# A change to a kernel

A Trainium2 kernel in raw Bass. Each change is traced through the code before it is run; then its result is given, and at the end why.

## The inputs

From the reference program:

~~~python
kernel_name = 'mk_gnn_preln_d4_gnn_r32_6f862b'
~~~

The reference program's inputs, by name, type and shape:

~~~text
x: float32 [3125, 256]
src: int32 [50000]
dst: int32 [50000]
edge_type_2: int32 [50000]
edge_type_8: int32 [50000]
L0_gnn_Wp1: float32 [256, 256]
L0_gnn_bp1: float32 [256]
L0_gnn_Wm1: float32 [256, 512]
L0_gnn_bm1: float32 [256]
L0_gnn_Wm2: float32 [256, 512]
L0_gnn_bm2: float32 [256]
L0_gnn_Wm3: float32 [256, 512]
L0_gnn_bm3: float32 [256]
L0_gnn_ln2_g: float32 [256]
L0_gnn_ln2_b: float32 [256]
L0_gnn_ln3_g: float32 [256]
L0_gnn_ln3_b: float32 [256]
L1_gnn_w_in: float32 [256, 256]
L1_gnn_b_in: float32 [256]
L1_gnn_wq: float32 [3, 256, 256]
L1_gnn_wk: float32 [3, 256, 256]
L1_gnn_wv: float32 [3, 256, 256]
L1_gnn_wp: float32 [3, 256, 256]
L1_gnn_bp: float32 [3, 256]
L2_gnn_W_rel: float32 [2, 256, 256]
L2_gnn_b_rel: float32 [2, 256]
L2_gnn_W_ih: float32 [1024, 256]
L2_gnn_b_ih: float32 [1024]
L2_gnn_b_hh: float32 [1024]
L2_gnn_W1: float32 [128, 256]
L2_gnn_b1: float32 [128]
L2_gnn_W2: float32 [128, 128]
L2_gnn_b2: float32 [128]
L2_gnn_W3: float32 [256, 128]
L2_gnn_b3: float32 [256]
L3_gnn_weight: float32 [8, 256, 256]
L3_gnn_sl_w: float32 [256, 256]
L3_gnn_sl_b: float32 [256]
~~~

## The kernel

This version passes the check below. Parts that the changes do not touch are left out, as marked.

~~~python
from contextlib import ExitStack
import concourse.bass as bass
from concourse import mybir
F32 = mybir.dt.float32
BF16 = mybir.dt.bfloat16
I32 = mybir.dt.int32
ALU = mybir.AluOpType
ACT = mybir.ActivationFunctionType
AX_X = mybir.AxisListType.X
P = 128
N = 3125
E = 50000
D = 256
K2 = D // P
TILES = -(-E // P)
BLOCKS = -(-N // P)
NODES = BLOCKS * P
RING = 16
OHS = 8
STEPS = -(-(TILES + BLOCKS - 1) // 32) * 32
# ... lines 21 to 26 stand in the diff
CHUNKS = SPAD // P
assert TILES <= SPAD and STEPS <= SPAD
CHUNK = 16
NCHUNK = STEPS // CHUNK
AHEAD = 48
LAG = 32
WHOLE = TILES + LAG + 1
# ... lines 34 to 36 left out
TRS = 5
PARTS = BLOCKS // TRS
ROW = D + 1
# ... lines 40 to 44 left out
REL2, REL8 = 2, 8
WIDES = 4
GATE_GROUPS = [[0]] + [[1 + 4 * q + k for k in range(4)] for q in range((BLOCKS - 1) // 4)]
GROUPS = [
# ... lines 49 to 51 left out
    [("typ", 2, REL8 * 256), ("self", 2, 256)],
# ... lines 53 to 55 left out
BIASES = ["br_0", "br_1", "bi", "bg", "bo", "hi", "hg", "ho", "b1", "b2"]
ROWS = ["bp1", "bm1", "bm2", "bm3", "ln2_g", "ln2_b", "ln3_g", "ln3_b", "b_in", "bp_0", "bp_1", "bp_2", "br_0", "br_1", "b3", "slb"]
def plan():
    s = [("start",), ("embed",), ("runs", "max", 1), ("runs", "max", 2), ("runs", "max", 3)]
    for layer in range(LAYERS):
        s += [("project", layer), ("attention", layer)]
    s += [("relate",), ("runs", "rel"), ("runs", "typ")]
    return s
def made(s):
    each = {"embed": {"turned": 1, "mm": 1, "centred": 1, "bn": 1, "rows": 1},
            "project": {"turned": 1, "mm": 1, "out": 1},
            "attention": {"turned": 1, "mm": 1, "out": 1, "rows": 1},
            "relate": {"turned2": 1, "centred": 1, "bn": 1}}
    each = dict(each.get(s[0], {}))
    if s[0] == "runs":
        each = {1: {"turned": 1, "mm": 2, "out": 1, "rows": 1},
                2: {"turned": 1, "turned2": 1, "mm": 2, "out": 2, "bn": 1, "rows": 1},
                3: {"turned": 1, "turned2": 2, "mm": 2, "out": 2, "bn": 1, "centred": 1, "rows": 1},
                "rel": {"turned": 1, "turned2": 1, "bn": 1, "centred": 1},
                "typ": {"mm": 1, "out": 1, "rows": 1}}[s[2] if s[1] == "max" else s[1]]
# ... lines 76 to 82 stand in the diff
            return ctx.enter_context(nc.sbuf_tensor(name, shape, dt))
        def sem(name):
            return ctx.enter_context(nc.semaphore(name))
        X = sb("X", [P, BLOCKS, D])
        HC = sb("HC", [P, 2 * K2 * NODES])
        flatH = HC[:, 0:K2 * NODES]
        flatC = HC[:, K2 * NODES:]
        H = flatH.rearrange("p (b d) -> p b d", d=D)
        H_cols = flatH.rearrange("p (c n) -> p c n", c=K2)
        B_cols = sb("B", [P, K2, NODES])
        flatB = B_cols[:].rearrange("p c n -> p (c n)")
        B = flatB.rearrange("p (b d) -> p b d", d=D)
        AM = sb("AM", [P, BLOCKS * ROW + BLOCKS * P])
        A = AM[:, 0:BLOCKS * D].rearrange("p (b d) -> p b d", d=D)
        A2 = HC[:, 2 * K2 * NODES - BLOCKS * ROW:].rearrange("p (b r) -> p b r", r=ROW)
        G = AM[:, 0:3 * BLOCKS * D // 2].bitcast(BF16).rearrange("p (b s d) -> p b s d", s=3, d=D)
        flatX = X[:].rearrange("p b d -> p (b d)")
        W = sb("W", [P, max(sum(k * m for _, k, m in g) for g in GROUPS)])
        Wfold = sb("Wfold", [P, 2, K2, D])
        bias = sb("bias", [P, len(BIASES), K2])
# ... lines 103 to 131 left out
        means = sb("means", [P, 2, BLOCKS, 2])
        spread_of = sb("spread_of", [P, 2, BLOCKS])
        scale_of = sb("scale_of", [P, 2, BLOCKS])
        iota_row = sb("iota_row", [P, P])
        tri = sb("tri", [P, P])
        idx_src = sb("idx_src", [P, SPAD], I32)
# ... lines 138 to 144 stand in the diff
        first_at = sb("first_at", [P, 1], I32)
        rdeg = sb("rdeg", [P, BLOCKS])
        score = sb("score", [P, 2, CHUNK])
        wcol = sb("wcol", [P, 2, CHUNK])
        fcol = sb("fcol", [P, 2, CHUNK])
        blk = sb("blk", [1, SPAD], I32)
# ... lines 151 to 156 left out
        edge_int = AM[:, 11 * SPAD:15 * SPAD].bitcast(I32).rearrange("p (a c e) -> p a c e", a=4, e=P)
        scratch = AM[:, 16 * SPAD:17 * SPAD]
        counts = AM[:, 17 * SPAD:17 * SPAD + 32]
        small = AM[:, 17 * SPAD + 32:17 * SPAD + 224].rearrange("p (j b) -> p j b", b=32)
        bound = AM[:, 17 * SPAD + 224:17 * SPAD + 224 + BLOCKS + 1]
        ge2 = AM[:, 17 * SPAD + 256:17 * SPAD + 256 + BLOCKS]
        bound_i = AM[:, 17 * SPAD + 288:17 * SPAD + 288 + 2 * (BLOCKS + 1)].bitcast(I32).rearrange("p (a b) -> p a b", a=2)
        where = AM[:, 17 * SPAD + 352:17 * SPAD + 352 + 2 * CHUNKS].rearrange("p (a c) -> p a c", a=2)
        has_col = AM[:, 17 * SPAD + 368:17 * SPAD + 368 + CHUNKS]
        first_loc = AM[:, 17 * SPAD + 376:17 * SPAD + 376 + CHUNKS]
        rows4 = ring[:].rearrange("p (c a e) -> p c a e", c=CHUNKS, a=4)
        attr = AM[:, 0:4 * SPAD].rearrange("p (a s) -> p a s", a=4)
        diag = AM[:, 4 * SPAD:6 * SPAD].rearrange("p (a s) -> p a s", a=2)
        row128 = AM[:, 6 * SPAD:7 * SPAD]
        pick = AM[:, 7 * SPAD:11 * SPAD].rearrange("p (c s) -> p c s", c=CHUNKS)
        run_dst = AM[:, 11 * SPAD:11 * SPAD + TILES].bitcast(I32)
        run_hi = AM[:, 12 * SPAD:12 * SPAD + 4 * TURNS]
        run_lo = AM[:, 13 * SPAD:13 * SPAD + 4 * TURNS]
        lo_hot = AM[:, 14 * SPAD:15 * SPAD].bitcast(BF16).rearrange("p (h k e) -> p h k e", h=2, k=4)
        hi_hot = AM[:, 15 * SPAD:15 * SPAD + 128].bitcast(BF16).rearrange("p (h k e) -> p h k e", h=2, k=4)
        nodes = AM[:, 15 * SPAD + 128:15 * SPAD + 448].rearrange("p (j b) -> p j b", b=32)
        far_row = AM[:, 16 * SPAD:16 * SPAD + P]
        node_ge = AM[:, 16 * SPAD + P:16 * SPAD + 2 * P]
        span_diag = AM[:, 16 * SPAD + 2 * P:16 * SPAD + 3 * P]
        first_rst = AM[:, 17 * SPAD:17 * SPAD + TILES]
        first_ge = AM[:, 18 * SPAD:18 * SPAD + TILES]
        first_col = AM[:, 18 * SPAD + 400:18 * SPAD + 402]
        quads = ring[:].rearrange("p (g k e) -> p g k e", g=4, k=4)
        load_int = ring[:, 0:4 * TILES].bitcast(I32).rearrange("p (a j) -> p a j", a=4)
        load_f = ring[:, 4 * TILES:5 * TILES]
        zero_row = work[0:1, 2304:2304 + D]
        tail_scan = work[:, 0:2 * (P + 1)].rearrange("p (c e) -> p c e", c=K2)
        first_row = work[:, 512:512 + D]
# ... lines 190 to 195 stand in the diff
            return slice(b * P, (b + 1) * P)
        in_cols = flatC[:, 0:TRS * D].rearrange("p (k d) -> p k d", d=D)
        rel_nodes = AM[:, 0:3 * D].rearrange("p (k d) -> p k d", d=D)
        rel_cols = AM[:, 3 * D:6 * D].rearrange("p (k d) -> p k d", d=D)
        rel_mid = AM[:, 6 * D:12 * D].rearrange("p (k m e) -> p k m e", k=3, e=P)
        rel_rows = AM[:, 12 * D:32 * D].rearrange("p (t k r d) -> p t k r d", t=2, k=TRS, r=REL2)
        sums = AM[:, 0:2048].rearrange("p (h c e) -> p h c e", h=2, c=K2)
        gate = {g: AM[:, 2048 + 1024 * i:3072 + 1024 * i].rearrange("p (c e) -> p c e", c=K2) for i, g in enumerate(("i", "g", "o"))}
        mid1 = AM[:, 5120:5632]
        mid2 = AM[:, 5632:6144]
        gate_nodes = AM[:, 6144:6912].rearrange("p (k d) -> p k d", d=D)
        def wide(k):
            return flatC[:, k * REL8 * D:(k + 1) * REL8 * D] if k < 3 else AM[:, 6912:6912 + REL8 * D]
# ... lines 209 to 214 left out
        for i, g in enumerate(GROUPS):
# ... lines 216 to 222 left out
        def bias_of(name, c):
            return bias[:, BIASES.index(name), c:c + 1]
        def row_of(name):
            return bias_rows[ROWS.index(name)]
# ... lines 227 to 229 left out
        loaded = sem("loaded")
        x_in = [sem(f"x_in{k}") for k in range(PARTS)]
# ... lines 232 to 258 left out
        rel_tabled = [sem(f"rel_tabled{k}") for k in range(2)]
# ... lines 260 to 269 left out
        wide_out = sem("wide_out")
        wided = [sem(f"wided{k}") for k in range(WIDES)]
        pooled = sem("pooled")
        written = [sem(f"written{q}") for q in range(TEAMS)]
        tails_turned = sem("tails_turned")
        tails_run = sem("tails_run")
# ... lines 276 to 285 stand in the diff
        hist_made = sem("hist_made")
        hist_done = sem("hist_done")
        prep_dve = sem("prep_dve")
        prep_pe = sem("prep_pe")
        high_made = sem("high_made")
        mid_made = sem("mid_made")
# ... lines 292 to 317 left out
        stored = sem("stored")
        block = ctx.enter_context(nc.Block())
        def before(n, kinds):
            return sum(1 for s in PLAN[:n] if s[0] in kinds)
        def past(n, what):
            return sum(made(s).get(what, 0) for s in PLAN[:n])
# ... lines 324 to 334 stand in the diff
        def drained(n, q):
            return before(n, ("runs",)) * len(range(q, TURNS, TEAMS))
        def begin(eng, n):
            eng.wait_ge(stage_done, n)
        def loads(s):
            return {"embed": 1, "project": 2, "relate": 5}[s[0]] + (s[1] if s[0] == "project" else 0) if s[0] != "runs" else \
                (1 if s[1] == "max" else 8)
        def weights_in(eng, n):
            eng.wait_ge(weighted, 16 * loads(PLAN[n]))
        def bias_rows_in(eng, count):
# ... lines 345 to 350 stand in the diff
                skip_runtime_bounds_check_because="the table is cut to the last block")[1]
            return regs
        @block.gpsimd
        def _(pool):
            pool.memset(ones[:], 1.0)
            pool.memset(epsc[:], EPS)
# ... lines 357 to 373 left out
            for n, s in enumerate(PLAN):
                if s[0] == "attention":
                    layer = s[1]
                    pool.wait_ge(tabled, 16 * PARTS * tables(n))
                    for t in range(STEPS):
# ... lines 379 to 382 left out
                        pool.indirect_dma_start(
                            held(t)[:, 0:D], None, table,
                            bass.IndirectOffsetOnAxis(ap=idx_src[:, t:t + 1], axis=0)).then_inc(landed[t % AHEAD], 16)
                elif s[0] == "runs":
                    src = {"max": table, "rel": table_rel, "typ": table_typ}[s[1]]
                    m = before(n, ("runs",))
                    if s[1] == "max":
                        pool.wait_ge(tabled, 16 * PARTS * tables(n))
                        pool.wait_ge(loaded, 16 * 6)
                    elif s[1] == "rel":
                        pool.wait_ge(rel_tabled[0], 16 * REL2 * 3)
                        pool.wait_ge(rel_tabled[1], 16 * REL2 * 2)
                    else:
                        begin(pool, n)
                        for k in range(WIDES):
                            pool.wait_ge(wided[k], 16 * len(range(k, BLOCKS, WIDES)))
                    for j in range(TILES):
                        k, g = j % SLOTS, j // 4
# ... lines 401 to 407 stand in the diff
                            bass.IndirectOffsetOnAxis(ap=run_idx[s[1]][:, j:j + 1], axis=0)).then_inc(landed[k], 16)
                    for q in range(TEAMS):
                        pool.wait_ge(written[q], 16 * (drained(n, q) + len(range(q, TURNS, TEAMS))))
                    pool.wait_ge(ends_known, 1)
                    pool.indirect_dma_start(
                        first_row, None, prefix[0:TILES * P], bass.IndirectOffsetOnAxis(ap=first_at[:, 0:1], axis=0)).then_inc(first_in, 16)
# ... lines 414 to 416 left out
                    for b in range(BLOCKS):
                        pool.indirect_dma_start(
                            B[:, b, :], None, prefix,
                            bass.IndirectOffsetOnAxis(ap=end_at[:, b:b + 1], axis=0)).then_inc(landed[b], 16)
        @block.sync
        def _(sp):
            def load(group, to, which=0):
                width = sum(k * m for _, k, m in GROUPS[group])
                sp.dma_start(to[:, 0:width], weights[group][which]).then_inc(weighted, 16)
            def load_row(name, k):
                sp.dma_start(brow[:, k, :], row_of(name)).then_inc(brow_in, 16)
            def write_table(n, rows):
                to = table.rearrange("(b p) d -> p b d", p=P)
                for i in range(PARTS):
                    sp.wait_ge(rows_made, past(n, "rows") + TRS * (i + 1))
                    sp.dma_start(to[:, TRS * i:TRS * (i + 1), :], rows[:, TRS * i:TRS * (i + 1), :]).then_inc(tabled, 16)
                    if PLAN[n] == ("runs", "max", 3):
                        sp.dma_start(stash[:, TRS * i:TRS * (i + 1), :], X[:, TRS * i:TRS * (i + 1), :]).then_inc(stashed, 16)
            for n, s in enumerate(PLAN):
                if s[0] == "start":
                    sp.dma_start(X[:, 0:TRS, :], xN[:, 0:TRS, :]).then_inc(x_in[0], 16)
# ... lines 438 to 440 left out
                    for k in range(1, PARTS):
                        sp.dma_start(X[:, TRS * k:TRS * (k + 1), :], xN[:, TRS * k:TRS * (k + 1), :]).then_inc(x_in[k], 16)
                    for a, part_in in enumerate((load_int[:, 0], load_int[:, 1], run_idx["max"][:], load_int[:, 2], load_int[:, 3])):
                        sp.dma_start(part_in, runs[a]).then_inc(loaded, 16)
                    sp.dma_start(bias[:], biases).then_inc(loaded, 16)
                    sp.wait_ge(rows_ready, 1)
                    sp.dma_start(prefix[TILES * P + P:TILES * P + P + 1], zero_row).then_inc(stored, 16)
                elif s[0] == "embed":
                    write_table(n, A)
                elif s[0] == "runs":
                    begin(sp, n)
                    m = before(n, ("runs",))
                    if m == 0:
                        sp.wait_ge(tabled, 16 * PARTS)
                        sp.wait_ge(stored, 16)
                        sp.dma_start(run_dst, runs[0]).then_inc(edges_in, 16)
                    elif m == 1:
                        for k, name in ((0, "bm2"), (2, "ln2_g"), (3, "ln2_b")):
                            load_row(name, k)
                    elif m == 2:
# ... lines 461 to 463 left out
                    elif s[1] == "rel":
                        load_row("b3", 0)
                        load(3, W[:])
                        load(4, ring[:])
                        load(5, Wfold[:].rearrange("p f c d -> p (f c d)"))
                    else:
# ... lines 470 to 480 stand in the diff
                            sp.wait_ge(hist_done, TURNS)
                            for a in range(4):
                                sp.dma_start(edge_int[:, a], edges[a].rearrange("(c p e) -> p c e", c=CHUNKS, e=P)).then_inc(edges_in, 16)
                        rows = flatC[:, g % TEAMS * 4 * D:(g % TEAMS * 4 + size) * D].rearrange("p (j d) -> p j d", d=D)
                        sp.wait_ge(pooled, m * TILES + 4 * g + size)
                        sp.dma_start(grid[:, 4 * g:4 * g + size, :], rows).then_inc(written[g % TEAMS], 16)
                    sp.wait_ge(fix_made, m + 1)
                    sp.dma_start(prefix[TILES * P:TILES * P + P], fixed_row).then_inc(fixed, 16)
                    if m == 0:
                        sp.wait_ge(rows_ready, 2)
                        sp.dma_start(step_rows.rearrange("(c q) a e -> q c a e", q=P), rows4).then_inc(stored, 16)
                    if s[1] == "max":
                        write_table(n, B if s[2] == 3 else A)
                    elif s[1] == "rel":
                        to = table_typ.rearrange("(b p r) d -> b p (r d)", p=P, r=REL8)
                        for b in range(BLOCKS):
                            sp.wait_ge(wide_out, 4 * (b + 1))
                            sp.dma_start(to[b], wide(b % WIDES)).then_inc(wided[b % WIDES], 16)
                    else:
                        for i in range(PARTS):
                            sp.wait_ge(rows_made, past(n, "rows") + TRS * (i + 1))
                            sp.dma_start(out[:, TRS * i:TRS * (i + 1), :], X[:, TRS * i:TRS * (i + 1), :]).then_inc(stored, 16)
                        sp.wait_ge(stored, 16 * (2 + PARTS))
                elif s[0] == "project":
                    begin(sp, n)
# ... lines 506 to 514 left out
                elif s[0] == "attention":
                    begin(sp, n)
                    sp.wait_ge(stored, 32)
                    chunks = before(n, ("attention",)) * NCHUNK
                    for c in range(NCHUNK):
                        if c >= 2:
                            sp.wait_ge(weights_turned, chunks + c - 1)
                        sp.dma_start(row_in[:, c % 2], step_rows[c * CHUNK:(c + 1) * CHUNK]).then_inc(rows_in[c % 2], 16)
                    if s[1] < LAYERS - 1:
                        write_table(n, B)
                    else:
                        sp.wait_ge(attended, LAYERS * STEPS)
                        for k in range(PARTS):
                            sp.dma_start(X[:, TRS * k:TRS * (k + 1), :], stash[:, TRS * k:TRS * (k + 1), :]).then_inc(x_in[k], 16)
                elif s[0] == "relate":
                    begin(sp, n)
                    for i in range(PARTS):
                        sp.wait_ge(rel_made, TRS * (i + 1))
                        for r in range(REL2):
                            to = table_rel[r * NODES:(r + 1) * NODES, :].rearrange("(b p) d -> p b d", p=P)
                            sp.dma_start(to[:, TRS * i:TRS * (i + 1), :], rel_rows[:, i % 2, :, r, :]).then_inc(rel_tabled[i % 2], 16)
        @block.scalar
        def _(act):
            def root(n, b, second=False):
                if second:
                    act.wait_ge(bn2_made, b + 1)
                    nc.scalar.activation(spread_of[:, 1, b:b + 1], means[:, 1, b, 1:2], ACT.Sqrt, bias=epsc[:]).then_inc(root2_made, 1)
                else:
                    act.wait_ge(bn_made, past(n, "bn") + b + 1)
                    nc.scalar.activation(spread_of[:, 0, b:b + 1], means[:, 0, b, 1:2], ACT.Sqrt, bias=epsc[:]).then_inc(root_made, 1)
            for n, s in enumerate(PLAN):
                t0, u0, m0, r0, o0 = past(n, "turned"), past(n, "turned2"), past(n, "mm"), past(n, "rows"), past(n, "out")
                if s[0] == "embed":
                    begin(act, n)
# ... lines 549 to 561 left out
                elif s[0] == "runs" and s[1] == "max":
                    begin(act, n)
# ... lines 564 to 596 left out
                elif s[0] == "project":
                    p0 = s[1] * BLOCKS
                    act.wait_ge(fold_made, s[1] + 1)
                    for f in range(2):
                        for c in range(K2):
                            last = nc.scalar.activation(Wfold[:, f, c, :], PS[:, 2 * f + c, 0:D], ACT.Copy,
                                                        scale=float(D) ** -0.5 if f == 0 else 1.0)
# ... lines 604 to 622 left out
                elif s[0] == "attention":
                    begin(act, n)
# ... lines 625 to 665 left out
                elif s[0] == "relate":
                    begin(act, n)
# ... lines 668 to 672 left out
                    def hide(b):
# ... lines 674 to 676 left out
                        for k in range(REL2 * K2):
                            last = nc.scalar.activation(rel_mid[:, b % 3, k, :], PS[:, 2, k * P:(k + 1) * P], ACT.Relu,
                                                        bias=bias_of(f"br_{k // K2}", k % K2))
                        last.then_inc(hidden, 1)
                    def clip_rel(b):
                        act.wait_ge(second_out, b + 1)
                        rows = rel_rows[:, b // TRS % 2, b % TRS]
                        nc.scalar.activation(rows, rows, ACT.Relu).then_inc(rel_made, 1)
# ... lines 685 to 689 left out
                        if 0 <= i - 5 < BLOCKS:
                            hide(i - 5)
                        if 0 <= i - 8 < BLOCKS:
                            clip_rel(i - 8)
                    act.wait_ge(rel_made, BLOCKS)
# ... lines 695 to 700 stand in the diff
                        act.wait_ge(turned, t0 + b + 1)
                        if q >= 2:
                            act.wait_ge(gate_done, 6 * (q - 1))
                        at = (b - GATE_GROUPS[q][0]) * P
                        nc.scalar.activation(sums[:, q % 2, :, at:at + P], halves(PS[:, 4, 0:D]), ACT.Copy).then_inc(spread, 1)
                    def gate_act(q, m):
# ... lines 707 to 711 left out
                        nc.scalar.activation(gate[name][:, c, 0:w], PS[:, m % 2, 0:w], fn, bias=bias_of("b" + name, c)).then_inc(gate_out, 1)
# ... lines 713 to 716 left out
                    def chain(q, k):
# ... lines 718 to 721 left out
                        nc.scalar.activation((mid1, mid2)[k][:, 0:w], PS[:, 2, 0:w], ACT.Relu, bias=bias_of(("b1", "b2")[k], 0)).then_inc(chain_out, 1)
# ... lines 723 to 725 left out
                    def widen(b, part):
                        m = 4 * b + part
                        act.wait_ge(wide_done, m + 1)
                        if part == 0 and b >= WIDES:
                            act.wait_ge(wided[b % WIDES], 16 * (b // WIDES))
                        nc.scalar.activation(wide(b % WIDES)[:, part * 512:(part + 1) * 512], PS[:, 6 + m % 2, :], ACT.Copy).then_inc(wide_out, 1)
# ... lines 732 to 751 left out
                    for q in range(groups):
# ... lines 753 to 756 left out
                        for k in range(4):
# ... lines 758 to 766 left out
                            if k == 2:
                                if q + 2 < groups:
                                    for m in range(4):
                                        gate_act(q + 2, m)
                                for b in after:
                                    root(n, b)
                                if q + 2 < groups:
                                    for m in range(4, 6):
                                        gate_act(q + 2, m)
# ... lines 776 to 781 stand in the diff
            def turn(bank, rows):
                for c in range(K2):
                    last = nc.tensor.transpose(PS[:, bank, c * P:(c + 1) * P], rows[:, c * P:(c + 1) * P], ident[:])
                return last
            def dense(bank, lhs, weight, begun=False):
                for c in range(len(lhs)):
# ... lines 788 to 791 left out
            for n, s in enumerate(PLAN):
                t0, u0, m0, c0, o0, r0 = (past(n, what) for what in ("turned", "turned2", "mm", "centred", "out", "rows"))
                if s[0] == "embed":
                    begin(pe, n)
# ... lines 796 to 812 left out
                elif s[0] == "project":
                    begin(pe, n)
                    weights_in(pe, n)
                    for f, (a, b) in enumerate((("wq", "wk"), ("wv", "wp"))):
# ... lines 817 to 835 left out
                elif s[0] == "runs":
                    begin(pe, n)
                    m = before(n, ("runs",))
# ... lines 839 to 874 left out
                    if s[1] == "max":
                        wide_w = wview[f"Wm{s[2]}"]
                        def pick_rows(c):
                            x = picks_before(n) + c
                            if c >= 2:
                                pe.wait_ge(pooled, m * TILES + PICKED[c - 2] + 1)
                            for g in range(QUADS):
                                pe.wait_ge(quad_made, QUADS * x + g + 1)
                                for b in range(4 * g, min(4 * g + 4, BLOCKS)):
                                    last = nc.tensor.matmul(PS[:, (2, 5)[c % 2], 0:D], quads[:, (QUADS * x + g) % 4, b % 4, :], A[:, b, :],
                                                            start=(b == 0), stop=(b == BLOCKS - 1))
                                last.then_inc(picked if g == QUADS - 1 else quad_used, 1)
                        pick_now = 0
                        for i in range(BLOCKS + 1):
                            while pick_now < len(picked_in(s)) and 4 * (s[2] - 1) * (i - 1) + 3 > PICKED[pick_now] - 12:
# ... lines 890 to 911 left out
                    pe.wait_ge(pooled, (m + 1) * TILES)
# ... lines 913 to 1038 left out
                elif s[0] == "attention":
# ... lines 1040 to 1083 left out
                    def turn_sums(b):
                        pe.wait_ge(attend_added, t0 + (TILES + b if b < BLOCKS - 1 else STEPS))
# ... lines 1086 to 1146 left out
        def _(dve):
# ... lines 1148 to 1152 left out
            def link(ins):
                dve.wait_ge(vec, mark(ins))
# ... lines 1155 to 1172 left out
            def centre(n, b, rows, to, freed, second=False):
                if freed:
                    dve.wait_ge(turned2 if PLAN[n][0] != "embed" else turned, freed)
# ... lines 1176 to 1180 left out
                V.tensor_scalar(to, rows, means[:, k, b, 0:1], scale_of[:, k, b:b + 1], ALU.subtract, ALU.mult).then_inc(centred, 1)
            def prepare():
# ... lines 1183 to 1194 left out
                for g in range(TURNS):
# ... lines 1196 to 1200 left out
                    V.tensor_tensor(hi_hot[:, g % 2, :, 0:BLOCKS], row[:, :, 0:BLOCKS].to_broadcast([P, 4, BLOCKS]),
                                    hi_at.to_broadcast([P, 4, BLOCKS]), ALU.is_equal).then_inc(hist_made, 1)
# ... lines 1203 to 1209 left out
                hist, upto, total, cum, el, begun, at_p, cross, empty, one_row = (nodes[:, j, 0:BLOCKS] for j in range(10))
# ... lines 1211 to 1284 left out
                first, cnt, cum, shift, step_d, ge = (small[:, j, 0:BLOCKS] for j in range(6))
# ... lines 1286 to 1321 left out
                link(V.tensor_scalar(row128, PS[:, 2, :], float(P), None, ALU.mult))
                yield
                link(V.tensor_scalar(blk[0:1, :], PS[0:1, 2, :], float(BLOCKS - 1), None, ALU.min))
# ... lines 1325 to 1333 left out
                for a in range(2):
                    last = V.tensor_scalar(rows4[:, :, a, :], PS[:, 5 + a, :].rearrange("p (c e) -> p c e", e=P), RESET, None, ALU.mult)
                link(last)
                yield
                link(V.scalar_tensor_tensor(first_loc, where[:, 1, :], -float(P), PS[:, 7, 0::P], ALU.mult, ALU.add))
# ... lines 1339 to 1360 left out
            for n, s in enumerate(PLAN):
                t0, u0, m0, r0, o0 = past(n, "turned"), past(n, "turned2"), past(n, "mm"), past(n, "rows"), past(n, "out")
# ... lines 1363 to 1366 left out
                elif s[0] == "embed":
                    begin(dve, n)
# ... lines 1369 to 1372 left out
                    for i in range(BLOCKS + 1):
                        if i < BLOCKS:
                            if i % TRS == 0:
                                dve.wait_ge(x_in[i // TRS], 16)
# ... lines 1377 to 1384 left out
                    dve.wait_ge(loaded, 16 * 6)
                    bi, hi = BIASES.index("bi"), BIASES.index("hi")
                    link(V.tensor_tensor(bias[:, bi:bi + 3, :], bias[:, bi:bi + 3, :], bias[:, hi:hi + 3, :], ALU.add))
                    link(V.tensor_tensor(run_rst[:], load_int[:, 0], load_int[:, 1], ALU.not_equal))
                    link(V.tensor_scalar(run_rst[:], run_rst[:], RESET, None, ALU.mult))
                    link(V.scalar_tensor_tensor(load_f, load_int[:, 2], float(NODES), run_idx["max"][:], ALU.mult, ALU.add))
                    link(V.tensor_copy(run_idx["rel"][:], load_f))
                    link(V.scalar_tensor_tensor(load_f, run_idx["max"][:], float(REL8), load_int[:, 3], ALU.mult, ALU.add))
                    link(V.tensor_copy(run_idx["typ"][:], load_f))
                elif s[0] == "runs":
                    begin(dve, n)
                    m = before(n, ("runs",))
                    most = s[1] == "max"
                    fade, join = (ALU.add, ALU.max) if most else (ALU.mult, ALU.add)
                    if s[1] == "rel":
                        link(V.tensor_scalar(run_rst[:], run_rst[:], -1.0, None, ALU.is_ge))
                        link(V.tensor_scalar(span_rst[:], span_rst[:], -1.0, None, ALU.is_ge))
                    link(V.memset(tail_scan[:, :, 0:1], RESET if most else 0.0))
# ... lines 1403 to 1405 left out
                    def inside():
                        if m == 0:
                            for _ in prepare():
                                yield
                        if most:
# ... lines 1411 to 1421 left out
                        elif s[1] == "rel":
# ... lines 1423 to 1429 left out
                                add_row(b, 1)
                                yield
                                dve.wait_ge(vec, added[b])
                                dve.wait_ge(mm_done, m0 + b + 1)
                                V.tensor_tensor(X[:, b, :], PS[:, b % 2, 0:D], X[:, b, :], ALU.add).then_inc(mm_out, 1)
                                yield
# ... lines 1436 to 1442 stand in the diff
                                    if (z - 4) % QUADS == QUADS - 1:
                                        dve.wait_ge(picked, (z - 4) // QUADS + 1)
# ... lines 1445 to 1460 stand in the diff
                        if j == 0:
                            dve.sem_inc(pooled, 1)
                        else:
                            dve.wait_ge(pooled, m * TILES + j)
                            V.scalar_tensor_tensor(run_slot(k), run_slot((j - 1) % SLOTS), run_rst[:, j:j + 1], fresh,
                                                   fade, join).then_inc(pooled, 1)
                        if j >= 13 and j % 12 in (0, 1, 3, 5, 7, 9, 11):
                            next(quads_inside, None)
                        if m == 0 or j % 4 == 3:
                            next(work_inside, None)
                    for _ in work_inside:
                        pass
                    dve.wait_ge(tails_turned, m + 1)
                    for c in range(K2):
                        last = V.tensor_tensor_scan(tail_scan[:, c, 1:P + 1], span_rst[:], PS[:, 3, c * P:(c + 1) * P],
                                                    RESET if most else 0.0, fade, join)
# ... lines 1477 to 1480 left out
                    if most:
# ... lines 1482 to 1486 left out
                        def gain(b):
                            dve.wait_ge(bn_made, past(n, "bn") + b + 1)
                            gained[b] = mark(V.scalar_tensor_tensor(H[:, b, :], H[:, b, :], means[:, 0, b, 0:1], brow[:, 2, :],
                                                                    ALU.subtract, ALU.mult))
                        def leave(b):
                            dve.wait_ge(vec, gained[b])
                            dve.wait_ge(scale_made, past(n, "bn") + b + 1)
                            if s[2] == 2:
                                V.scalar_tensor_tensor(A[:, b, :], H[:, b, :], scale_of[:, 0, b:b + 1], brow[:, 3, :],
                                                       ALU.mult, ALU.add).then_inc(rows_made, 1)
                            else:
                                dve.wait_ge(vec, added[b])
                                ready[b] = mark(V.scalar_tensor_tensor(X[:, b, :], H[:, b, :], scale_of[:, 0, b:b + 1], X[:, b, :],
                                                                       ALU.mult, ALU.add))
# ... lines 1501 to 1529 left out
                    elif s[1] == "rel":
                        ticks, ready = {}, {}
                        def cell(q):
                            w = P * len(GATE_GROUPS[q])
                            dve.wait_ge(gate_out, 6 * q + 4)
                            V.tensor_tensor(gate["i"][:, :, 0:w], gate["i"][:, :, 0:w], gate["g"][:, :, 0:w], ALU.mult).then_inc(cell_made, 1)
                        def mix(q):
# ... lines 1537 to 1539 left out
                            V.tensor_tensor(gate["o"][:, :, 0:w], gate["o"][:, :, 0:w], gate["i"][:, :, 0:w], ALU.mult).then_inc(mixed, 1)
# ... lines 1541 to 1569 left out
                    else:
                        for b in range(BLOCKS):
                            dve.wait_ge(landed[b], 16 * (landings(n, b) + columns(s, b) + 1))
                            dve.wait_ge(mm_out, o0 + BLOCKS)
                            V.scalar_tensor_tensor(X[:, b, :], B[:, b, :], rdeg[:, b:b + 1], X[:, b, :], ALU.mult, ALU.add).then_inc(rows_made, 1)
# ... lines 1575 to 1605 left out
                elif s[0] == "attention":
# ... lines 1607 to 1616 left out
                    def score_of(t):
# ... lines 1618 to 1621 left out
                        V.tensor_tensor_reduce(junk, PS[:, t % 3, 0:D], held(t)[:, 0:D], 1.0, 0.0, ALU.mult, ALU.add,
                                               score[:, t // CHUNK % 2, t % CHUNK:t % CHUNK + 1]).then_inc(scored, 1)
                    def softmax_part(c, k):
# ... lines 1625 to 1630 left out
                        elif k == 5:
# ... lines 1632 to 1635 left out
                        elif k == 7:
# ... lines 1637 to 1639 left out
                        elif k == 8:
                            dve.wait_ge(carry_copied, c0 + c + 1)
                            V.scalar_tensor_tensor(run_max, row[:, 2, :], carry_in, run_max, ALU.add, ALU.max).then_inc(merged, 1)
                        elif k == 9:
                            dve.wait_ge(merged, c0 + c + 1)
                            V.tensor_tensor_scan(node_max[:, ::-1], row[:, 1, ::-1], run_max[:, ::-1], LOW, ALU.add, ALU.max).then_inc(node_done, 1)
                        elif k == 10:
# ... lines 1647 to 1650 left out
                        elif k == 12:
                            dve.wait_ge(exp_done, c0 + c + 1)
                            V.scalar_tensor_tensor(rescale, ident[0:CHUNK, 0:CHUNK], exp_out[:, P:P + 1], ident[0:CHUNK, 0:CHUNK],
                                                   ALU.mult, ALU.subtract).then_inc(rescale_made, 1)
                        elif k == 13:
# ... lines 1656 to 1661 left out
                    def take(u, block):
# ... lines 1663 to 1665 left out
                        to = A2[:, bass.ds(block, 1), :].rearrange("p o d -> p (o d)")
                        V.scalar_tensor_tensor(to, to, fcol[:, u // CHUNK % 2, u % CHUNK:u % CHUNK + 1], PS[:, 3 + u % 3, 0:ROW],
                                               ALU.mult, ALU.add).then_inc(attend_added, 1)
# ... lines 1669 to 1672 left out
                    def sum_of(b):
                        dve.wait_ge(attend_added, t0 + (TILES + b if b < BLOCKS - 1 else STEPS))
                        sums_in[b] = mark(V.tensor_scalar(rcol[:, b:b + 1], A2[:, b, D:ROW], SM_EPS, None, ALU.add))
                    def add_sums(b):
                        dve.wait_ge(vec, inverted[b])
                        dve.wait_ge(mm_done, mm + b + 1)
                        V.scalar_tensor_tensor(B[:, b, :], PS[:, (2, 6)[b % 2], 0:D], rcol[:, b:b + 1], B[:, b, :],
                                               ALU.mult, ALU.add).then_inc(mm_out, 1)
# ... lines 1681 to 1699 left out
                elif s[0] == "relate":
                    begin(dve, n)
                    ticks, ready = {}, {}
                    for i in range(BLOCKS + 7):
                        if 0 <= i - 7 < BLOCKS:
                            b = i - 7
                            dve.wait_ge(second_done, b + 1)
                            if b >= 2 * TRS and b % TRS == 0:
                                dve.wait_ge(rel_tabled[b // TRS % 2], 16 * REL2 * (b // (2 * TRS)))
                            V.tensor_tensor(rel_rows[:, b // TRS % 2, b % TRS], PS[:, 3, :].rearrange("p (r d) -> p r d", r=REL2),
# ... lines 1710 to 1714 left out
                        if i < BLOCKS:
                            b = i
                            if b % TRS == 0:
                                dve.wait_ge(x_in[b // TRS], 32)
# ... lines 1719 to 1722 left out
def edge_rows(src, dst):
    import numpy as np
    pad = SPAD * P - E
    d = np.concatenate([np.full(1, -1, np.int32), dst, np.full(pad + 1, 9999, np.int32)])
    return np.stack([d[1:-1], d[:-2], d[2:], np.concatenate([src, np.zeros(pad, np.int32)])])
def run_rows(src, dst, type2, type8):
    import numpy as np
    pad = TILES * P - E
    d = np.concatenate([np.full(1, -1, np.int32), dst, np.full(pad, 9999, np.int32)])
    rest = [np.concatenate([a, np.zeros(pad, np.int32)]) for a in (src, type2, type8)]
    return np.stack([d[1:], d[:-1], *rest]).reshape(5, P, TILES)
# ... lines 1734 to 1739 stand in the diff
    from concourse.bass_utils import run_bass_kernel_spmd
    a = {k: np.asarray(v) for k, v in inputs.items()}
    def halves(w):
        return w.reshape(w.shape[0] // P, P, w.shape[1]).transpose(1, 0, 2)
    def group(ws):
        return np.concatenate([halves(w).reshape(P, -1) for w in ws], axis=1)
    x = a["x"]
    xN = np.zeros((NODES, D), x.dtype)
    xN[:N] = x
    xN = np.ascontiguousarray(xN.reshape(BLOCKS, P, D).transpose(1, 0, 2))
    ih = a["L2_gnn_W_ih"]
    w = [
        group([a["L0_gnn_Wp1"].T, a["L0_gnn_Wm1"].T, a["L0_gnn_Wm2"].T, a["L0_gnn_Wm3"].T,
               a["L1_gnn_w_in"]])[None],
        np.stack([group([a["L1_gnn_wq"][i].T, a["L1_gnn_wk"][i].T, a["L1_gnn_wv"][i].T, a["L1_gnn_wp"][i]]) for i in range(LAYERS)]),
        group([a["L2_gnn_W_rel"][0].T, a["L2_gnn_W_rel"][1].T])[None],
        group([a["L3_gnn_weight"].transpose(1, 0, 2).reshape(D, REL8 * D), a["L3_gnn_sl_w"].T])[None],
# ... lines 1757 to 1762 left out
    bias = np.zeros((len(b), D), x.dtype)
    for i, v in enumerate(b):
        bias[i, :len(v)] = v
    bias = np.ascontiguousarray(bias.reshape(len(b), K2, P).transpose(2, 0, 1))
    rows = [a["L0_gnn_bp1"], a["L0_gnn_bm1"], a["L0_gnn_bm2"], a["L0_gnn_bm3"], a["L0_gnn_ln2_g"], a["L0_gnn_ln2_b"],
            a["L0_gnn_ln3_g"], a["L0_gnn_ln3_b"], a["L1_gnn_b_in"], *a["L1_gnn_bp"], *a["L2_gnn_b_rel"], a["L2_gnn_b3"], a["L3_gnn_sl_b"]]
    rows = np.ascontiguousarray(np.broadcast_to(np.stack(rows)[:, None, :], (len(rows), P, D)))
    nc = bacc.Bacc("TRN2", target_bir_lowering=False, num_devices=1)
    arrays = {}
    def put(name, v):
        arrays[name] = np.ascontiguousarray(v)
        return nc.dram_tensor(name, v.shape, mybir.dt.from_np(v.dtype), kind="ExternalInput").ap()
# ... lines 1775 to 1781 stand in the diff
                            ("step_rows", (SPAD, 4, P), F32), ("prefix", (TILES * P + P + 1, D), F32)):
        args.append(nc.dram_tensor(name, shape, dt, kind="Internal").ap())
    gnn_kernel(nc, *args)
    r = run_bass_kernel_spmd(nc, [arrays], core_ids=[0])
    got = r.results[0]["outN"]
    return np.ascontiguousarray(got.transpose(1, 0, 2).reshape(NODES, D)[:N])
~~~

## The check

Each version is built for the chip and then run in the instruction-level simulator with its race detector on. The run must end, and the outputs must be finite and agree with the reference within bounds. A version can fail by a data race, a semaphore race, a deadlock, NaN or inf, wrong values, a read of memory that it has not written, or a refusal by the build. The simulator fills memory that was never written with NaN and refuses most reads of bytes that still belong to an earlier tile.

## Change 1, to the kernel above

~~~diff
--- before.py
+++ after.py
@@ -21,6 +21,9 @@
 SLOTS = 24
 TEAMS = SLOTS // 4
 TURNS = -(-TILES // 4)
+BY_SP, BY_ACT = 6, 7
+SINGLES = BY_SP + BY_ACT
+BITE = 32
 PICKED = list(range(37, TILES - 5, 12))
 QUADS = -(-BLOCKS // 4)
 SPAD = 512
@@ -76,7 +79,7 @@
     return {k: v * BLOCKS for k, v in each.items()}
 def picked_in(s):
     return PICKED if s[:2] == ("runs", "max") and s[2] > 1 else []
-def gnn_kernel(nc, edges, runs, picks, xN, weights, biases, bias_rows, out, table, table_rel, table_typ, stash, step_rows, prefix):
+def gnn_kernel(nc, edges, runs, picks, singles, xN, weights, biases, bias_rows, out, table, table_rel, table_typ, stash, step_rows, prefix):
     PLAN = plan()
     with ExitStack() as ctx:
         def sb(name, shape, dt=F32):
@@ -138,7 +141,7 @@
         dloc = sb("dloc", [P, SPAD])
         run_idx = {n: sb(f"run_{n}", [P, TILES], I32) for n in ("max", "rel", "typ")}
         node_id = sb("node_id", [P, BLOCKS])
-        far_src = sb("far_src", [P, 4, P], I32)
+        far_src = sb("far_src", [P, 3, P], I32)
         run_rst = sb("run_rst", [P, TILES])
         span_rst = sb("span_rst", [P, P])
         end_at = sb("end_at", [P, BLOCKS], I32)
@@ -190,6 +193,19 @@
         fixed_row = work[:, 768:768 + D]
         def run_slot(k):
             return flatC[:, k * D:(k + 1) * D]
+        def swept(s):
+            return TILES if s[1] == "max" else TILES - SINGLES
+        def single(j):
+            return AM[:, (j - TILES + SINGLES) * D:(j - TILES + SINGLES + 1) * D]
+        def single_sem(j):
+            return x_in[(j - TILES + SINGLES) // 3 if j < TILES - BY_ACT else 2 + (j - TILES + BY_ACT) // 4]
+        def singles_in(n, j):
+            k, rounds = (j - TILES + SINGLES) // 3 if j < TILES - BY_ACT else 2 + (j - TILES + BY_ACT) // 4, before(n, ("runs",)) - 2
+            return 16 * (2 + rounds * P * (3, 3, 4, 3)[k])
+        one_at = 4096
+        one_src = AM[0:1, one_at:one_at + SINGLES * P].bitcast(I32)
+        one_type = AM[0:1, one_at + SINGLES * P:one_at + 2 * SINGLES * P].bitcast(I32)
+        one_f = AM[0:1, one_at + 2 * SINGLES * P:one_at + 3 * SINGLES * P]
         def halves(v):
             return v.rearrange("p (c e) -> p c e", c=K2)
         def cols(b):
@@ -276,10 +292,11 @@
         tails_back = sem("tails_back")
         first_in = sem("first_in")
         fix_made = sem("fix_made")
-        far_in = [sem(f"far_in{k}") for k in range(4)]
+        far_in = [sem(f"far_in{k}") for k in range(3)]
         quad_made = sem("quad_made")
         quad_used = sem("quad_used")
         picked = sem("picked")
+        singles_known = sem("singles_known")
         fixed = sem("fixed")
         ends_known = sem("ends_known")
         edges_in = sem("edges_in")
@@ -324,11 +341,11 @@
         def tables(n):
             return sum(1 for s in PLAN[:n] if s[0] == "embed" or s[:2] == ("runs", "max") or s[0] == "attention" and s[1] < LAYERS - 1)
         def columns(s, k, upto=TILES):
-            return sum(1 for j in range(k, upto, SLOTS) if j not in picked_in(s)) if k < SLOTS else 0
+            return sum(1 for j in range(k, min(upto, swept(s)), SLOTS) if j not in picked_in(s)) if k < SLOTS else 0
         def picks_before(n):
             return sum(len(picked_in(s)) for s in PLAN[:n])
         def far_before(n, k):
-            return sum(len(picked_in(s)[k::4]) for s in PLAN[:n])
+            return sum(len(picked_in(s)[k::3]) for s in PLAN[:n])
         def landings(n, k):
             return (before(n, ("attention",)) * len(range(k, STEPS, AHEAD))
                     + sum(columns(s, k) + (1 if k < BLOCKS else 0) for s in PLAN[:n] if s[0] == "runs"))
@@ -345,6 +362,17 @@
             eng.wait_ge(brow_in, 16 * count)
         def part(b, a):
             return G[:, bass.ds(b, 1), a, :].rearrange("p o d -> p (o d)")
+        def fetch(eng, rows, first, j, p, count):
+            regs = nc.values_load_multi_w_load_instructions(
+                one_src[0:1, bass.ds(first, count)], engines=(eng.engine,), min_val=0, max_val=rows.shape[0] - 1,
+                skip_runtime_bounds_check_because="the indices are the graph's own")[1]
+            for i in range(count):
+                eng.dma_start(single(j)[p + i:p + i + 1, :], rows[bass.ds(regs[i], 1), :]).then_inc(single_sem(j), 16)
+                yield
+        def fetch_all(eng, rows, first_j, columns_of):
+            for j in range(first_j, first_j + columns_of):
+                for p in range(0, P, BITE):
+                    yield from fetch(eng, rows, (j - TILES + SINGLES) * P + p, j, p, BITE)
         def block_regs(eng, s, count=RING):
             regs = nc.values_load_multi_w_load_instructions(
                 blk[0:1, bass.ds(s, count)], engines=(eng.engine,), min_val=0, max_val=BLOCKS - 1,
@@ -401,7 +429,7 @@
                         if j >= SLOTS and j % 4 == 0:
                             pool.wait_ge(written[g % TEAMS], 16 * (drained(n, g % TEAMS) + g // TEAMS))
                             pool.wait_ge(pooled, m * TILES + j - SLOTS + 5)
-                        if j in picked_in(s):
+                        if j in picked_in(s) or j >= swept(s):
                             continue
                         pool.indirect_dma_start(
                             run_slot(k), None, src,
@@ -470,11 +498,27 @@
                         load_row("slb", 1)
                     grid = prefix[0:TILES * P].rearrange("(p j) d -> p j d", j=TILES)
                     far = 0
+                    one_by_one = iter(())
+                    if s[1] != "max":
+                        if s[1] == "typ":
+                            for k in range(WIDES):
+                                sp.wait_ge(wided[k], 16 * len(range(k, BLOCKS, WIDES)))
+                        else:
+                            sp.wait_ge(rel_tabled[0], 16 * REL2 * 3)
+                            sp.wait_ge(rel_tabled[1], 16 * REL2 * 2)
+                        sp.dma_start(one_src, singles[0:1, :]).then_inc(loaded, 16)
+                        sp.dma_start(one_type, singles[1 if s[1] == "rel" else 2:2 if s[1] == "rel" else 3, :]).then_inc(loaded, 16)
+                        one_by_one = fetch_all(sp, table_rel if s[1] == "rel" else table_typ, TILES - SINGLES, BY_SP)
                     for g in range(TURNS):
+                        if s[1] != "max" and g >= 1:
+                            if g == 1:
+                                sp.wait_ge(singles_known, 1 if s[1] == "rel" else 2)
+                            for _ in range(9):
+                                next(one_by_one, None)
                         while far < len(picked_in(s)) and picked_in(s)[far] // 4 - 10 <= g:
-                            if far >= 4:
-                                sp.wait_ge(quad_made, QUADS * (picks_before(n) + far - 3))
-                            sp.dma_start(far_src[:, far % 4, :], picks[far:far + 1, :].to_broadcast([P, P])).then_inc(far_in[far % 4], 16)
+                            if far >= 3:
+                                sp.wait_ge(quad_made, QUADS * (picks_before(n) + far - 2))
+                            sp.dma_start(far_src[:, far % 3, :], picks[far:far + 1, :].to_broadcast([P, P])).then_inc(far_in[far % 3], 16)
                             far += 1
                         size = min(4, TILES - 4 * g)
                         if m == 0 and g == 29:
@@ -695,6 +739,9 @@
                     act.sem_inc(stage_done, 1)
                 elif s == ("runs", "rel"):
                     begin(act, n)
+                    act.wait_ge(singles_known, 1)
+                    for _ in fetch_all(act, table_rel, TILES - BY_ACT, BY_ACT):
+                        pass
                     funcs = (("i", ACT.Sigmoid), ("g", ACT.Tanh), ("o", ACT.Sigmoid))
                     def take_ends(b):
                         q = (b + 3) // 4
@@ -776,6 +823,11 @@
                                     cell(q + 2)
                     act.wait_ge(wide_out, 4 * BLOCKS)
                     act.sem_inc(stage_done, 1)
+                elif s == ("runs", "typ"):
+                    begin(act, n)
+                    act.wait_ge(singles_known, 2)
+                    for _ in fetch_all(act, table_typ, TILES - BY_ACT, BY_ACT):
+                        pass
         @block.tensor
         def _(pe):
             pe.wait_ge(consts, 3)
@@ -1436,7 +1488,7 @@
                     def make_quads():
                         x0 = picks_before(n)
                         for c in range(len(picked_in(s))):
-                            dve.wait_ge(far_in[c % 4], 16 * (far_before(n, c % 4) + c // 4 + 1))
+                            dve.wait_ge(far_in[c % 3], 16 * (far_before(n, c % 3) + c // 3 + 1))
                             for g in range(QUADS):
                                 z = QUADS * (x0 + c) + g
                                 if z >= 4:
@@ -1445,16 +1497,28 @@
                                     else:
                                         dve.wait_ge(quad_used, (z - 4) // QUADS * (QUADS - 1) + (z - 4) % QUADS + 1)
                                 size = min(4, BLOCKS - 4 * g)
-                                src = far_src[:, c % 4, :].rearrange("p (o e) -> p o e", o=1).to_broadcast([P, size, P])
+                                src = far_src[:, c % 3, :].rearrange("p (o e) -> p o e", o=1).to_broadcast([P, size, P])
                                 at = node_id[:, 4 * g:4 * g + size].rearrange("p (k o) -> p k o", o=1).to_broadcast([P, size, P])
                                 V.tensor_tensor(quads[:, z % 4, 0:size, :], src, at, ALU.is_equal).then_inc(quad_made, 1)
                                 yield
+                    if not most:
+                        dve.wait_ge(loaded, 16 * (8 if s[1] == "rel" else 10))
+                        if s[1] == "rel":
+                            link(V.scalar_tensor_tensor(one_f, one_type, float(NODES), one_src, ALU.mult, ALU.add))
+                        else:
+                            link(V.scalar_tensor_tensor(one_f, one_src, float(REL8), one_type, ALU.mult, ALU.add))
+                        V.tensor_copy(one_src, one_f).then_inc(singles_known, 1)
                     work_inside, quads_inside = inside(), make_quads()
                     for j in range(TILES):
                         k = j % SLOTS
                         if j in picked_in(s):
                             dve.wait_ge(picked, picks_before(n) + PICKED.index(j) + 1)
                             fresh = PS[:, (2, 5)[PICKED.index(j) % 2], 0:D]
+                        elif j >= swept(s):
+                            q = j // 4 % TEAMS
+                            dve.wait_ge(written[q], 16 * (drained(n, q) + j // 4 // TEAMS))
+                            dve.wait_ge(single_sem(j), singles_in(n, j))
+                            fresh = single(j)
                         else:
                             dve.wait_ge(landed[k], 16 * (landings(n, k) + columns(s, k, j + 1)))
                             fresh = run_slot(k)
@@ -1734,6 +1798,9 @@
 def picked_rows(rows):
     import numpy as np
     return np.ascontiguousarray(rows[2][:, PICKED].T)
+def single_rows(rows):
+    import numpy as np
+    return np.ascontiguousarray(rows[2:5, :, TILES - SINGLES:].transpose(0, 2, 1).reshape(3, SINGLES * P))
 def kernel(**inputs):
     import numpy as np
     import concourse.bacc as bacc
@@ -1775,7 +1842,8 @@
     e = put("edges", edge_rows(a["src"], a["dst"]))
     by_run = run_rows(a["src"], a["dst"], a["edge_type_2"], a["edge_type_8"])
     runs, picks = put("runs", by_run), put("picks", picked_rows(by_run))
-    args = [e, runs, picks, put("xN", xN), [put(f"w{i}", v) for i, v in enumerate(w)], put("bias_in", bias), put("bias_rows", rows)]
+    singles = put("singles", single_rows(by_run))
+    args = [e, runs, picks, singles, put("xN", xN), [put(f"w{i}", v) for i, v in enumerate(w)], put("bias_in", bias), put("bias_rows", rows)]
     args.append(nc.dram_tensor("outN", (P, BLOCKS, D), F32, kind="ExternalOutput").ap())
     for name, shape, dt in (("table", (NODES, D), F32), ("table_rel", (REL2 * NODES, D), F32),
                             ("table_typ", (REL8 * NODES, D), F32), ("stash", (P, BLOCKS, D), F32),
~~~

### Trace

1. The hunks, in order.
- Constants: BY_SP=6, BY_ACT=7, SINGLES=13, BITE=32.
- `gnn_kernel` gains a DRAM input `singles`.
- `far_src` goes from 4 to 3 slots.
- New views on AM: `single(j)`, `one_src`, `one_type`, `one_f`. New helpers: `swept`, `single_sem`, `singles_in`.
- `far_in` goes to 3 semaphores and `singles_known` is added, so the semaphore count is unchanged.
- `columns` and `far_before` are recounted.
- `fetch` and `fetch_all` are new: register loads plus one-row DMAs.
- Pool skips `j >= swept(s)`.
- SP loads the indices and issues 6 columns; ACT issues 7 columns in rel and in typ.
- DVE waits on 3 far slots, computes the indices, and reads `single(j)`.
- The host builds `singles`.

2. Constants. TILES = ceil(50000/128) = 391, BLOCKS = 25, TURNS = 98 and QUADS = 7. For rel and typ `swept` is 378, so the singles are j = 378..390. SP has 378..383 and ACT has 384..390. `single(378)` is AM 0:256 and `single(390)` is AM 3072:3328. `one_src` is 4096:5760, `one_type` 5760:7424 and `one_f` 7424:9088. AM is 25*257+25*128 = 9625 wide, so all fit, and the four areas are disjoint.

3. Does the host order match? `rows[2:5, :, 378:]` is (3,128,13). The transpose makes it (3,13,128), so the flat index is (j-378)*128+p. `fetch_all` passes `(j - TILES + SINGLES) * P + p` for p = 0, 32, 64, 96. Rows 2, 3, 4 are src, type2, type8. In rel, `one_type*NODES + one_src` equals the formula of `run_idx["rel"]`; in typ, `one_src*REL8 + one_type` equals that of `run_idx["typ"]`. The largest values, 6399 and 25599, are exact in fp32. Indices agree.

4. Is `one_src` ready before registers read it? SP issues two DMAs on `loaded`, whose earlier total is 5+1 = 6. DVE waits for 16*8 in rel and 16*10 in typ, each the complete total. The `link` orders `one_f` before `tensor_copy(one_src, one_f)`, which increments `singles_known`. SP waits for 1 or 2 at g==1 before its first `next`, and ACT waits for the same value. SP's g==0 store needs pooled, which DVE reaches after the index work, and the index work needs only DMAs SP has already issued. No cycle.

5. Does AM still hold live data when these areas are overwritten? In relate, `rel_rows` occupies 3072:8192. SP waits `rel_tabled[0]` 16*2*3 and `rel_tabled[1]` 16*2*2, all five stored parts, before loading `one_src`. `rel_mid` at 1536:3072 is consumed before `second_done`, which precedes `rel_made`; ACT ends relate on `act.wait_ge(rel_made, BLOCKS)`, and `begin` follows. In typ, `wide(3)` at 6912:8960 overlaps `one_type` and `one_f`; SP waits on every `wided[k]` first, and DVE's `one_f` write follows through `loaded`.

6. What of the gate buffers inside rel? `sums` (0:2048) and `gate["i"]` overlap `single`, and `gate["o"]` overlaps `one_src`. ACT writes them after `turned` of the run ends, which exist only after the scan, the prefix stores and the end gathers. DVE has by then read every single row, and SP finished its register loads before its last stores. ACT's own loads precede in its program. For typ, all engines that fetch pass `begin`, raised after `wide_out` reaches 100. Lines 1423-1429 and 839-874 are left out; use of AM inside the rel or typ scan cannot be inspected there.

7. Are the DMA'd table rows complete? ACT does not itself wait on `rel_tabled`, or for the full count of any `wided[k]`, before its fetches. SP waited on them before the `loaded` DMAs, DVE waited on `loaded`, and ACT waits on DVE's `singles_known`. The order carries through.

8. Semaphore values on `x_in`. They stand at 32 after start and the last attention layer, and relate waits `x_in[..], 32` before rel. Groups are 378-380, 381-383, 384-387, 388-390, of 3, 3, 4, 3 columns. In rel `before` is 3, so rounds = 1: `x_in[0]` target is 16*(2+384) = 6176, `x_in[2]` 16*(2+512) = 8224. In typ rounds = 2, and `x_in[2]` gives 16416. Each target is the whole group's sum at 16 per row, so out-of-order DMA completion cannot meet it early; the Trainium skill on DMA says only the full increment proves landing. The skill does not say what the largest semaphore value is.

9. Does SP issue enough? It needs 6*128 = 768 rows. From g = 1 it does 9 per turn, 97*9 = 873, finishing at turn 86. Tiles 378.. belong to turns 94 and later, so DVE never waits on a row SP would issue later. ACT issues 896 without waiting on the scan. Its other rel work starts at `turned` and is only post-scan work, so no engine needs that work meanwhile on the printed lines.

10. DVE overwrites `run_slot(k)` for a single with no pool landing to order it. At j = 378, g = 94, q = 4, the wait is `drained + 94//6 = 15`. Team 4's earlier turns are 4, 10, ..., 88, which is 15. Tile 354, the previous holder of slot 18, is in turn 88. At j = 390, g = 97, q = 1: 97//6 = 16 turns 1..91, and tile 366 is in turn 91. SP's stores of those turns precede, so the wait is both sufficient and reachable.

11. The landed counts. Pool skips j >= 378 and `columns` uses `min(upto, swept(s))`, in both `landings` and the end-gather waits. For k = 18 in rel, j = 18..354 remain: 15 landings on both sides. Pool still performs its turn waits before `continue`, all reachable.

12. Three far slots. At far >= 3, SP waits for QUADS*(picks_before + far - 2), the completion of pick far-3, the former holder. Pick far is issued at g = 3*far-1, with tiles through 12*far-5 already pooled. Pick far-3's seventh quad comes after tile 24+12*(far-3) = 12*far-12, earlier than that. For far = 3: turn 8, quads of pick 0 done at j = 24, tile 31 pooled. `far_in[c % 3]` counts c//3+1 and `far_before` uses `[k::3]`. No deadlock, no overwrite.

13. Operand legality. The STT and copy run on one partition of SBUF, int32 in and fp32 out, then fp32 to int32, as `load_f` does over all partitions. DMA rows are [1,256] from DRAM at a register row into one partition, issued from SP and ACT, which are HWDGE and need no cast. All 128 partitions of each single are filled before use. BITE = 32 registers per load is twice RING; the register limit is not stated by the Trainium skill.

14. Weighing. No fault was found on the printed lines. Remaining doubts are register pressure with 32 values on SP or ACT, a semaphore value of 16416, and unseen AM uses. The riskiest new access is DVE reading `single(j)` filled by row DMAs from two queues; `dve.wait_ge(single_sem(j), singles_in(n, j))` closes it. The forecast is a pass.

Verdict before the run: it passes the check (chance of passing: 75 in 100).

### Result

The version passed the check. It also gave the right result on a Trainium2 chip.

## Why change 1 passed

A near version deadlocked:

~~~text
DeadlockException: Deadlock detected!
simulate(): machine quiescent with 34 timeline(s) still parked — deadlock:
  core 0 I-10402: parked on SemWait { wait: SyncWait { sync_type: semaphore, id: 154, ant_name: Some("written0"), wait_mode: sem_ge_imm, wait_value: Some(1088), wait_reg: None }, receive_overhead_ns: 8 }
  core 0 I-121594: parked on SemWait { wait: SyncWait { sync_type: semaphore, id: 105, ant_name: Some("x_in1"), wait_mode: sem_ge_imm, wait_value: Some(6176), wait_reg: None }, receive_overhead_ns: 11 }
[cut]
~~~

From that version to this one:

~~~diff
--- before.py
+++ after.py
@@ -514,5 +514,5 @@
                             if g == 1:
                                 sp.wait_ge(singles_known, 1 if s[1] == "rel" else 2)
-                            for _ in range(8):
+                            for _ in range(9):
                                 next(one_by_one, None)
                         while far < len(picked_in(s)) and picked_in(s)[far] // 4 - 10 <= g:
~~~

The place most easily broken is the pace at which SP issues its single-row loads. SP does them between its `grid` stores, and each store first waits `sp.wait_ge(pooled, m * TILES + 4 * g + size)`. DVE cannot pool tile 381, in turn 95, before `x_in[1]` holds 16*(2+384) = 6176, which takes all 768 SP rows. So all 768 must be issued before SP blocks on turn 95's store.

With `range(9)` the total through turn 86 is 86*9 = 774, so the last row goes out in turn 86. With `range(8)` SP has issued 95*8 = 760 rows by turn 95 and the last eight would come in turn 96. Turn 95's store waits on tiles 381 to 383, and tile 381 waits on those rows: a cycle.

The message fits. `x_in1` is parked at 6176, the rel target. `written0` at 1088 = 16*(51+17) is likely Pool's wait after its tile loop in rel, since turn 96, the last of team 0, was never stored. The cut list does not show SP's own wait. The deciding rule comes from the code: a queue must issue what its own later wait depends on before it reaches that wait.

The trace in hindsight. The forecast was right. Step 9 decided it: it counted 768 rows against 97*9 = 873, put the end at turn 86, and set that against the turns that read the singles. Step 8 gave the 6176 that the near version's message repeats.

Step 3 is false in "The largest values, 6399 and 25599": those are the last rows of the tables; sources below N = 3125 give at most 6324 and 24999, still exact in fp32.

Step 6 named left-out lines on AM use, and step 9's claim for ACT kept to the printed lines. The pass, with the right result on the chip, settles the doubts over 32 registers per load, a semaphore value of 16416 and those AM uses for this case.

To carry over. When loads are spread over the turns of a queue that also waits on the consumer of those loads, multiply the rate by the turns before the first wait that needs them, rather than by all turns. Here 8*97 = 776 covers 768 in total, yet 8*95 = 760 at the deciding wait does not.
